# A change to a kernel

A Trainium2 kernel in raw Bass. Each change is traced through the code before it is run; then its result is given, and at the end why.

## The inputs

From the reference program:

~~~python
kernel_name = 'mk_flamingo_gated_d2_seqx_r8_46d15c'
~~~

The reference program's inputs, by name, type and shape:

~~~text
x: float32 [2, 256, 128]
ctx_1024: float32 [2, 512, 128]
mask_1x1xSxS2_bk0: bool [1, 1, 256, 512]
mask_BxSxS2_bk1: bool [2, 256, 512]
g_xattn: float32 [2]
g_ffn: float32 [2]
L0_xattn_Wq: float32 [128, 128]
L0_xattn_bq: float32 [128]
L0_xattn_Wk: float32 [128, 128]
L0_xattn_bk: float32 [128]
L0_xattn_Wv: float32 [128, 128]
L0_xattn_bv: float32 [128]
L0_xattn_Wo: float32 [128, 128]
L0_xattn_bo: float32 [128]
L0_ffn_weight: float32 [128, 128]
L1_xattn_W_Q: float32 [1024, 128]
L1_xattn_b_Q: float32 [1024]
L1_xattn_W_K: float32 [1024, 128]
L1_xattn_b_K: float32 [1024]
L1_xattn_W_V: float32 [1024, 128]
L1_xattn_b_V: float32 [1024]
L1_xattn_W_out: float32 [128, 1024]
L1_xattn_b_out: float32 [128]
L1_ffn_Wg: float32 [128, 32]
L1_ffn_W1: float32 [32, 128, 64]
L1_ffn_W2: float32 [32, 64, 128]
L1_ffn_W3: float32 [32, 128, 64]
L1_ffn_Ws1: float32 [128, 128]
L1_ffn_Ws2: float32 [128, 128]
L1_ffn_Ws3: float32 [128, 128]
~~~

## The kernel

This version passes the check below. Parts that the changes do not touch are left out, as marked.

~~~python
import concourse.bass as bass
from concourse import mybir
from contextlib import ExitStack
F32 = mybir.dt.float32
F32R = mybir.dt.float32r
BF16 = mybir.dt.bfloat16
U8 = mybir.dt.uint8
ALU = mybir.AluOpType
ACT = mybir.ActivationFunctionType
X = mybir.AxisListType.X
P = 128
B, SQ, SK = 2, 256, 512
TOK = B * SQ
NT = TOK // P
NC = B * SK // P
NQ = SQ // P
NK = SK // P
LN_EPS = 1e-5
COL, NCOLS = {}, 0
for _name, _n in (("bq0", 1), ("bk0", 1), ("bq00", 1), ("bk00", 1), ("bq1", 8), ("bk1", 8), ("gates", 4), ("lo_k", 1), ("lo_q", 1),
                  ("neg_half", 4), ("bv0", 1), ("bv1", 8)):
    COL[_name], NCOLS = slice(NCOLS, NCOLS + _n), NCOLS + _n
FAR = 1.7e38
EXPERTS, HID, TOP = 32, 64, 4
CAP = 4 * TOK * TOP // EXPERTS
PAIRS = EXPERTS // 2
HALVES = PAIRS + 1
LEAD = 6
NS, NP, NCOL = 3, 6, 8
NV = 4
NV1 = 3
NKQ = 3
class Block:
    def __init__(self, m, layer, b, g, first):
        self.m, self.layer, self.b, self.g, self.first = m, layer, b, g, first
        self.heads, self.width, self.depth = ((4, 32, 8), (2, 64, 64))[layer]
        self.groups = (4, 8)[layer]
        self.units = self.heads * NQ
        self.end = first + self.units
        last = layer == 1 and b == B - 1 and g == self.groups - 1
        self.mix_at = self.end + (1 if last else (2, 3)[layer])
        late = layer == 1 and b == B - 1 and g >= self.groups - 2
        self.copy_at = self.mix_at + (2 if layer == 1 and not late else 1)
        self.out_at = self.copy_at + (0 if last else 1)
def make_blocks():
    blocks, first = [], 0
    for layer in range(2):
        for b in range(B):
            for g in range((4, 8)[layer]):
                blocks.append(Block(len(blocks), layer, b, g, first))
                first = blocks[-1].end
    return blocks
BLOCKS = make_blocks()
TOTAL = BLOCKS[-1].end
EXPERTS_AT = TOTAL - 1
QUADS = PAIRS // 2
STEPS = QUADS + 1
LN01_AT = 6
L1_AT = BLOCKS[8].first
Y_DONE = {(k.layer, k.b): k.out_at + 1 for k in BLOCKS if k.g == k.groups - 1}
LATE_JOBS = {"ln": 7, "logits": 8, "rank": 11, "turn_gate": 14}
LATE_ROUTER = {3: (0, 1), 5: (3,), 9: (6, 10), 11: (11, 12)}
HIDDEN_AT = {e: (e,) for e in range(2 * STEPS)}
HIDDEN_AT.update({STEPS: (), STEPS + 1: (STEPS, STEPS + 1)})
JOB_BANKS = 4
TWO_BANKS_AT = 60
def make_plan():
    before = [("k", 0), ("ln", 0, 0), ("kn", 0), ("q", 0), ("qn", 0)]
    plan = {1: [("v0", 0)]}
    for k in BLOCKS[8:]:
        plan.setdefault(k.first - (14 if k.m == 9 else 12 if k.m == 10 else 13 if k.g or k.b else 15), []).append(("k", k.m))
        plan.setdefault(k.first - (12 if k.m == 8 else 11), []).append(("q", k.m))
    for n, name in enumerate(("kn", "qn", "v0")):
        plan.setdefault(LN01_AT + (7, 9, 15)[n], []).append((name, 1))
    for two in range(8):
        for half in range(2):
            plan.setdefault(BLOCKS[8 + 2 * two].first - 4 + 4 * half, []).append(("v1", two, half))
# ... lines 78 to 82 left out
        for o, job in ((1, ("turn_x", b)), (3, ("rotate", b)), (7, ("turn_xq", b)), (9, ("ffn", b)),
                       (14, ("ln", 2, b))):
            plan.setdefault(Y_DONE[0, b] + o, []).append(job)
    after = {}
# ... lines 87 to 110 left out
    after = {o: tuple(js) for o, js in after.items()}
    return before, plan, after, number, place, highs
BEFORE, PLAN, AFTER, NUMBER, PLACE, HIGHS = make_plan()
SECOND_BANK = next(j for j in PLACE if PLACE[j] == (1, 1))
MORE_ON_ACT = (36, 40, 42, 46, 48, 68, 70, 78, 80, 102, 110, 112)
GATE_SLOTS = 4
RING = 3
LAG = 3
WEIGHTS_AT = dict(zip((88, 90, 92, 94, 96, 98, 106, 107, 109, 110, 112, 113, 115, 116, 118, 119, 122, 123, 124, 125, 126, 127), range(22)))
WEIGHTS_LATER = {0: (22,), 1: (23, 24), 2: (25, 26)}
def on_act(u):
    return u % 2 == 1 or u in MORE_ON_ACT
SPLIT_AT = dict(zip((23, 33, 42, 49, 54, 58, 62, 66, 70, 74, 77, 80),
                    [("ctx", 0), ("ctx", 1)] + [("w1", g) for g in range(8)] + [("ctx", 2), ("ctx", 3)]))
EXPERT_PIECES = (slice(0, 6), slice(6, 12), slice(12, HALVES))
PIECES_FROM = 14
MASKS_AT = (16, 26, 35, 41)
VALUES_AT = {4: (0, (0, 1, 2, 3)), 28: (1, (0, 1)), 37: (1, (2, 3))}
def mixes(k):
    return k.b + 1 if k.layer == 0 else k.m - 5
def turns_of_stack0(m):
    return m // 4 + (1 if m % 4 else 0)
def turns_of_stack(m):
    return (m - 8) // NKQ + 1
def turn_home(u):
    return u % 3 if u < L1_AT else u % 2
def score_home(u):
    return u % 3 if u < L1_AT else (u + 1) % 2
def maxed_before(u):
    return max((v + 1 for v in range(u) if score_home(v) == score_home(u)), default=0)
def copies_before(i, u):
    return (u - i + 2) // 3
def unit(u):
    k = [k for k in BLOCKS if k.first <= u < k.end][0]
    return (k, *divmod(u - k.first, NQ))
def build(nc, a, out):
    ctx = ExitStack()
    with ctx:
        def sb(name, shape, dt=F32):
            return ctx.enter_context(nc.sbuf_tensor(name, shape, dt))
        def sem(name):
            return ctx.enter_context(nc.semaphore(name))
        bank = [ctx.enter_context(nc.psum_tensor(f"bank{i}", [P, 512], F32)) for i in range(8)]
# ... lines 154 to 158 left out
        u_bank, v_bank, moe_bank = (bank[0], bank[2]), (bank[1], bank[3], bank[5]), (bank[4], bank[7])
        ident = sb("ident", [P, P])
# ... lines 161 to 167 left out
        tanh_g = sb("tanh_g", [P, 4])
        warm = sb("warm", [P, 1])
        x_sb = sb("x_sb", [P, NT, P])
# ... lines 171 to 178 left out
        tmp = sb("tmp", [P, NQ, P])
# ... lines 180 to 246 left out
        def w1_part(n, g):
            return (w1_early if g < 4 else w1_late)[:, g % 4, n, :, :]
        def w1_values(n, g):
            return (w1_early if g < 4 else w1_late)[:, g % 4:g % 4 + 2, n, 2, :]
# ... lines 251 to 256 left out
        yT = tmp[:, :, :].rearrange("p t c -> p (t c)")
# ... lines 258 to 262 left out
        def expert_step(low, which, d):
            if d < QUADS:
                return homes[3 * d + which][:, 256 * low:256 * low + 256]
            c = 256 * (which % 2) + 128 * low
            return homes[3 * d + which // 2][:, c:c + 128]
        def expert_part(low, which, p):
            d, i = divmod(p, 2)
            return expert_step(low, which, d)[:, i * P:(i + 1) * P]
# ... lines 271 to 309 left out
        y_used = sem("y_used")
# ... lines 311 to 315 left out
        late_sc_ready = sem("late_sc_ready")
        sel_ready = sem("sel_ready")
        wgt_ready = sem("wgt_ready")
        gate_staged = sem("gate_staged")
        gate_loaded = [sem(f"gate_loaded{i}") for i in range(GATE_SLOTS)]
        u_ready = sem("u_ready")
        v_ready = sem("v_ready")
        silu_ready = sem("silu_ready")
        prod_ready = sem("prod_ready")
        hid_ready = sem("hid_ready")
        high_hid_ready = sem("high_hid_ready")
        low_hid_ready = sem("low_hid_ready")
        last_low_ready = sem("last_low_ready")
        weights_split = sem("weights_split")
        yT_ready = sem("yT_ready")
        y_turned = sem("y_turned")
        down_done = sem("down_done")
        stored = sem("stored")
        BY_DVE, BY_POOL = ((0, 0), (3, 1)), ((0, 1), (2, 0), (2, 1), (3, 0))
        LN = {(0, 0): 0, (0, 1): 1, (1, 0): 2, (2, 0): 3, (1, 1): 4, (2, 1): 5, (3, 0): 6, (3, 1): 7}
        def ln_tiles(n, b):
            return range(NQ * b, NQ * b + NQ)
        def normed_rows(n, b):
            return (xn_ready, NQ * (BY_DVE.index((n, b)) + 1)) if (n, b) in BY_DVE else (xn_by_pool, NQ * (BY_POOL.index((n, b)) + 1))
        def gated(e):
            return e + 1 - (e + 1) // STEPS
        def jobs_done(groups):
            return 1 + max(n for j, n in NUMBER.items() if (j[0] in ("k", "q") and j[1] - 16 in groups)
                           or (j[0] == "v1" and 2 * j[1] - 8 in groups))
        def freed(job):
            return job_free[PLACE[job][0]], PLACE[job][1] + 1
        staged_k = nc.dram_tensor("staged_k", (B, P, 2, SK), F32R, kind="Internal").ap()
        staged_gate = nc.dram_tensor("staged_gate", (B, PAIRS, 2, SQ), F32, kind="Internal").ap()
        staged_q = nc.dram_tensor("staged_q", (B, P, 4, SQ), F32R, kind="Internal").ap()
        block = ctx.enter_context(nc.Block())
        @block.sync
        def _(sp):
            sp.dma_start(x_sb[:, 0:NQ, :], a["x"][:, 0:NQ, :]).then_inc(ld["x0"], 16)
            sp.dma_start(ctxT[:, 0:SK], a["ctxT"][:, 0:SK]).then_inc(ld["ctx0"], 16)
            sp.dma_start(w0T[:, 0:2, :], a["w0T"][:, 0:2, :]).then_inc(ld["w0"], 16)
            sp.dma_start(fw[:, :], a["L0_ffn_weight"]).then_inc(ld["fw"], 16)
            sp.dma_start(m0_u8[:, :, :], a["mask0"]).then_inc(ld["m0"], 16)
            sp.dma_start(w0T[:, 2:4, :], a["w0T"][:, 2:4, :]).then_inc(ld["w0v"], 16)
            sp.dma_start(x_sb[:, NQ:NT, :], a["x"][:, NQ:NT, :]).then_inc(ld["x1"], 16)
            sp.dma_start(ctxT[:, SK:2 * SK], a["ctxT"][:, SK:2 * SK]).then_inc(ld["ctx1"], 16)
            sp.dma_start(bo0[:, :], a["L0_xattn_bo"].partition_broadcast(P)).then_inc(ld["bo0"], 16)
            sp.dma_start(had[:, :], a["hadamard"]).then_inc(ld["had"], 16)
            def stage_k0(b):
                sp.wait_ge(*freed(("kn", b)))
                for low, src in ((0, k1_high[:, b, :]), (1, k1_low[:, b, :])):
                    sp.dma_start(staged_k[b, :, low, :].bitcast(F32), src.bitcast(F32)).then_inc(k_staged[b], 16)
            def stage_q0(b):
                sp.wait_ge(*freed(("qn", b)))
                for low in range(2):
                    sp.dma_start(staged_q[b, :, low::2, :].bitcast(F32),
                                 q1_split[:, b, low, :].bitcast(F32).unsqueeze(1).to_broadcast([P, 2, SQ])).then_inc(q_staged[b], 16)
            def stack_k0(k):
                i, c = k.m % 4, 32 * k.g
                sp.wait_ge(k_staged[k.b], 32)
                if k.m >= 4:
                    sp.wait_ge(scored, BLOCKS[k.m - 4].end)
                sp.dma_start(k0[:, i, :].bitcast(F32),
                             staged_k[k.b, c:c + 32, :, :].bitcast(F32).rearrange("c j k -> (c j) k").unsqueeze(1)
                             .to_broadcast([64, 2, SK])).then_inc(stacked0[i], 16)
            def stack_q0(k):
                i, c = k.m % 4, 32 * k.g
                sp.wait_ge(q_staged[k.b], 32)
                if k.m >= 4:
                    sp.wait_ge(scored, BLOCKS[k.m - 4].end)
                for h in range(4):
                    sp.dma_start(q0[32 * h:32 * h + 32, i, h, :].bitcast(F32),
                                 staged_q[k.b, c + 8 * h:c + 8 * h + 8, :, :].bitcast(F32)
                                 .rearrange("c j q -> (c j) q")).then_inc(stacked0[i], 16)
# ... lines 389 to 405 left out
            def stack_k(k):
                i, s = k.m % 2, k.m % NKQ
                sp.wait_ge(*freed(("k", k.m)))
                sp.wait_ge(scored, BLOCKS[k.m - NKQ].end)
                for h in range(2):
                    sp.dma_start(k1_both[own[h], s, h, :].bitcast(F32), k1_low[own[h], i, :].bitcast(F32)).then_inc(k_stacked[s][h], 16)
                    sp.dma_start(k1_both[own[1 - h], s, h, :].bitcast(F32), k1_high[own[h], s, :].bitcast(F32)).then_inc(k_stacked[s][h], 16)
            def stack_q(k):
                i, s = k.m % 2, k.m % NKQ
                sp.wait_ge(high_ready, HIGHS["q", k.m])
                sp.wait_ge(scored, BLOCKS[k.m - NKQ].end)
                for h in range(2):
                    sp.dma_start(q1[own[h], s, h, :, :].bitcast(F32),
                                 q1_split[own[h], i, 0, :].bitcast(F32).unsqueeze(1).to_broadcast([64, 2, SQ])).then_inc(q_stacked[s][h], 16)
                    if h == 0:
                        sp.wait_ge(*freed(("q", k.m)))
                    sp.dma_start(q1_both[own[1 - h], s, h, :].bitcast(F32),
                                 q1_split[own[h], i, 1, :].bitcast(F32)).then_inc(q_stacked[s][h], 16)
# ... lines 424 to 429 left out
                            w, name, part = (we1, we3, we2)[n % 3], ("we1", "we3", "we2")[n % 3], EXPERT_PIECES[n // 3]
                            sp.wait_ge(job_done, NUMBER["out", B - 1] + 1)
                            sp.wait_ge(ctx_split, 2 * B)
                            sp.wait_ge(w1_split, 8)
                            sp.wait_ge(mask_ready[1], B * NQ)
                            sp.dma_start(w[:, part, :], a[name][:, part, :]).then_inc(ld[f"moe{n // 3}"], 16)
            def load_gates(b, d):
                n = b * QUADS + d
                if n >= GATE_SLOTS:
                    b_old, d_old = divmod(n - GATE_SLOTS, QUADS)
                    sp.wait_ge(hid_ready, b_old * STEPS + d_old + 1)
                for h in range(2):
                    sp.dma_start(gate_rows[n % GATE_SLOTS][own[h], :].rearrange("p (i t) -> p i t", i=2),
                                 staged_gate[b, 2 * d:2 * d + 2, h, :].partition_broadcast(HID)).then_inc(gate_loaded[n % GATE_SLOTS], 16)
            def store(b):
                sp.wait_ge(y_used, 3 + b)
                sp.dma_start(out.rearrange("b (t p) d -> p b t d", p=P)[:, b, :, :],
                             x_sb[:, NQ * b:NQ * b + NQ, :]).then_inc(stored, 16)
            sp.wait_ge(job_done, jobs_done(range(8)))
            for b in range(B):
                sp.wait_ge(*freed(("turn_gate", b)))
                sp.dma_start(staged_gate[b].rearrange("p h t -> (p h) t"), gateT[b]).then_inc(gate_staged, 16)
                sp.wait_ge(gate_staged, 16 * (b + 1))
                for d in range(QUADS):
                    load_gates(b, d)
            for b in range(B):
                store(b)
            sp.wait_ge(stored, 16 * B)
        @block.gpsimd
        def _(pool):
            late = [0]
            def publish_late(ins):
                late[0] += 1
                ins.then_inc(late_ready, 1)
                pool.wait_ge(late_ready, late[0])
            def power_of(n, b):
                pool.wait_ge(var_ready, LN[n, b] + 1)
                ts = ln_tiles(n, b)
                cols = slice(ts[0], ts[-1] + 1)
                pool.tensor_tensor(rstd[:, cols], veps[:, cols], neg_half[:, cols], ALU.pow).then_inc(rstd_ready, 1)
            def rows_of(n, b):
                if (n, b) in BY_POOL:
                    pool.wait_ge(rstd_ready, LN[n, b] + 1)
                    for i in ln_tiles(n, b):
                        pool.tensor_scalar(xn[:, i, :], x_sb[:, i, :], mv[:, i, 0:1], rstd[:, i:i + 1],
                                           ALU.subtract, ALU.mult).then_inc(xn_by_pool, 1)
            def rstd_of(n, b):
                power_of(n, b)
                rows_of(n, b)
            def norm(u):
                pool.wait_ge(recipped, u + 1)
                p = probs[:, u % NP, :]
                pool.tensor_scalar(p, p, rsum[:, u % NCOL:u % NCOL + 1], 1.0, ALU.mult, ALU.mult).then_inc(normed, 1)
            splits = [0]
            def split(high, low, full, ready):
                splits[0] += 1
                pool.tensor_scalar(high, full, 1.0, 1.0, ALU.mult, ALU.mult).then_inc(split_step, 1)
                pool.wait_ge(split_step, splits[0])
                pool.tensor_tensor(low, full, high.bitcast(F32), ALU.subtract).then_inc(ready, 1)
            def split_part(what, n):
                if what == "ctx":
                    if n % 2 == 0:
                        pool.wait_ge(ld[f"ctx{n // 2}"], 16)
                    c = slice(n * SQ, (n + 1) * SQ)
                    split(ctx_high[:, c], ctx_low[:, c], ctxT[:, c], ctx_split)
                else:
                    pool.wait_ge(ld["w1"], 16)
                    if n == 4:
                        pool.wait_ge(scored, TOTAL // 2)
                    split(w1_part(0, n), w1_part(1, n), w1_full[:, n, :, :], w1_split)
# ... lines 500 to 514 left out
            def low_hid(e):
                if e >= 2 * STEPS - 2:
                    return
                cols = 2 * SQ if e % STEPS < QUADS else SQ
                pool.wait_ge(high_hid_ready, e + 1)
                if e >= RING:
                    pool.wait_ge(down_done, e + 1 - RING)
                pool.tensor_tensor(hid_low[:, e % RING, 0:cols], hidT[:, e % RING, 0:cols], hid_high[:, e % RING, 0:cols].bitcast(F32),
                                   ALU.subtract).then_inc(low_hid_ready, 1)
# ... lines 524 to 530 left out
            pool.wait_ge(ld["m0"], 16)
            pool.tensor_scalar(mask0[:, :, :], m0_u8[:, :, :], FAR, -FAR, ALU.mult, ALU.add).then_inc(mask_ready[0], 1)
            publish_late(pool.memset(q0[:, 2:4, :, :].bitcast(F32), 0.0))
            publish_late(pool.memset(val[:, 1:NV, :, :], 0.0))
            def values(b, g):
                if b:
                    pool.wait_ge(mixed, g + 1)
                pool.wait_ge(*freed(("v0", b)))
                cols_of = [x[:, :, :].rearrange("p k (h j c) -> p k h j c", h=4, j=4)[:, :, :, g, :] for x in (val[:, g, :, :], v_flat)]
                pool.tensor_scalar(cols_of[0], cols_of[1], 1.0, 1.0, ALU.mult, ALU.mult).then_inc(val_ready, 1)
            def scale_bias(layer):
                pool.wait_ge(tanh_ready, 1)
                pool.wait_ge(*((ld["bo1"], 32) if layer else (ld["bo0"], 16)))
                bo = (bo0, bo1)[layer]
                pool.tensor_scalar(bo[:, :], bo[:, :], tanh_g[:, layer:layer + 1], 1.0, ALU.mult, ALU.mult).then_inc(bias_scaled, 1)
            def add_bias(layer, b):
                pool.wait_ge(bias_scaled, layer + 1)
                pool.wait_ge(*normed_rows(2 * layer, b))
                x = x_sb[:, NQ * b:NQ * b + NQ, :]
                pool.tensor_tensor(x, x, (bo0, bo1)[layer][:, :].unsqueeze(1).to_broadcast([P, NQ, P]), ALU.add).then_inc(biased, 1)
            for t in range(-LEAD, TOTAL):
                for b in range(B):
# ... lines 553 to 600 left out
        def _(act):
# ... lines 602 to 604 left out
            def exp(u):
                act.wait_ge(maxed, u + 1)
                if u >= NP:
                    act.wait_ge(turned, u - NP + 1)
                if u >= NCOL:
                    act.wait_ge(recipped, u - NCOL + 1)
                c = u % NCOL
                act.activation(probs[:, u % NP, :], masked[:, u % NS, :], ACT.Exp, scale=-1.0,
                               bias=neg_max[:, c:c + 1], accum_out=sums[:, c:c + 1]).then_inc(exped, 1)
            def copy_turned(u):
                k, h, qt = unit(u)
                act.wait_ge(turned, u + 1)
                if k.m >= 2:
                    act.wait_ge(mixed, k.m - 1)
                i = turn_home(u)
                act.activation(probsT[:, k.m % 2, h, :, qt * P:qt * P + P],
                               (turn_bank if k.layer else turn_bank0)[i][:, :].rearrange("p (k q) -> p k q", q=P),
                               ACT.Copy).then_inc((copied if k.layer else copied0)[i], 1)
            def mix_copy(k):
                n = mixes(k)
                act.wait_ge(mixed, k.m + 1)
                if n in (3, 4):
                    act.wait_ge(job_done, NUMBER["out", n - 3] + 1)
                elif n > 4:
                    act.wait_ge(projected_out, n - 4)
                bias = bv1[:, k.g:k.g + 1] if k.layer else bv0[:, 0:1]
                act.activation(mixT[:, n % 2, :], mix_bank[:, 0:SQ], ACT.Identity, bias=bias).then_inc(mix_copied, 1)
            def job(j):
                name, n = j[0], NUMBER[j]
                if name in ("v0", "v1", "ffn", "rank", "rotate", "out") or j == ("ln", 0, 0):
# ... lines 635 to 663 left out
                elif name == "ln":
                    ts = ln_tiles(*j[1:])
                    c = slice(ts[0] * P, (ts[-1] + 1) * P)
                    if j[1] == 2:
                        act.activation(x1_high[:, c], job_bank[:, 0:SQ], ACT.Copy).then_inc(x1_high_ready, 1)
                    elif j[1] == 3:
                        act.activation(xnT[:, 0, c], job_bank[:, 0:SQ], ACT.Copy).then_inc(half_done, 1)
                        act.activation(x1_high[:, c], job_bank[:, 0:SQ], ACT.Copy).then_inc(x1_high_ready, 1)
                    else:
                        act.activation(xnT[:, j[1] % 3, c], job_bank[:, 0:SQ], ACT.Copy).then_inc(free, 1)
                elif name == "turn_x":
                    act.activation(xnT[:, 1, j[1] * SQ:(j[1] + 1) * SQ], job_bank[:, 0:SQ], ACT.Copy).then_inc(free, 1)
                elif name == "turn_fw":
                    act.activation(fwT[:, :], job_bank[:, 0:P], ACT.Copy).then_inc(free, 1)
                elif name == "turn_xq":
                    act.activation(xqT[:, :], job_bank[:, 0:SQ], ACT.Copy).then_inc(free, 1)
                elif name == "logits":
                    if j[1]:
# ... lines 682 to 693 left out
                elif name == "turn_gate":
                    act.activation(gateT[j[1]], job_bank[0:EXPERTS, 0:SQ], ACT.Copy).then_inc(free, 1)
            act.wait_ge(warm_ready, 1)
            act.activation(warm[:, :], warm[:, :], ACT.Exp)
            act.wait_ge(ld["cols"], 16)
            for j in BEFORE:
                job(j)
            act.activation(tanh_g[:, :], gates[:, :], ACT.Tanh).then_inc(tanh_ready, 1)
            def attend(t):
                for k in BLOCKS:
                    if t == k.copy_at and (k.layer or k.g == 3):
                        mix_copy(k)
                for j in PLAN.get(t - 1, ()):
                    job(j)
                if 0 <= t + LEAD - 2 < TOTAL:
                    exp(t + LEAD - 2)
                if 0 <= t - 1 < TOTAL and on_act(t - 1):
                    copy_turned(t - 1)
            for t in range(-LEAD, EXPERTS_AT):
                attend(t)
                if t == EXPERTS_AT - 1:
                    act.activation(warm[:, :], warm[:, :], ACT.Silu)
            def high_hid(e):
                cols = 2 * SQ if e % STEPS < QUADS else SQ
                act.wait_ge(hid_ready, e + 1)
                if e >= RING:
                    act.wait_ge(down_done, e + 1 - RING)
                act.activation(hid_high[:, e % RING, 0:cols], hidT[:, e % RING, 0:cols], ACT.Copy).then_inc(high_hid_ready, 1)
            def copy_y(b):
                act.wait_ge(down_done, (b + 1) * STEPS)
                if b:
                    act.wait_ge(y_turned, b)
                act.activation(yT, moe_bank[b][:, 0:SQ], ACT.Copy).then_inc(yT_ready, 1)
            for b in range(B):
                for p in range(HALVES):
                    e, n = b * STEPS + p // 2, b * HALVES + p
                    if b == 0 and p % 2 == 0:
                        attend(EXPERTS_AT + p)
                        attend(EXPERTS_AT + p + 1)
                    if p % 2 == 0:
                        wide = 2 * SQ if p < PAIRS else SQ
                        act.wait_ge(u_ready, e + 1)
                        if e >= 2:
                            act.wait_ge(hid_ready, e - 1)
                        act.activation(silu[:, e % 2, 0:wide], u_bank[e % 2][:, 0:wide], ACT.Silu).then_inc(silu_ready, 1)
                        if n + 1 == LATE_JOBS["ln"]:
                            job(("ln", 3, 1))
                        if n == LATE_JOBS["logits"] + 2:
                            job(("logits", 1))
                        if n == LATE_JOBS["turn_gate"] - 2:
                            job(("turn_gate", 1))
                        for done in HIDDEN_AT.get(e - 1, ()):
                            high_hid(done)
                    if n == HALVES + 7:
                        copy_y(0)
            high_hid(2 * STEPS - 1)
            copy_y(1)
        @block.vector
        def _(dve):
            steps = [0]
            def step(ins):
                steps[0] += 1
                ins.then_inc(dve_step, 1)
                dve.wait_ge(dve_step, steps[0])
            def steps_of(instructions):
                for ins in instructions:
                    steps[0] += 1
                    ins.then_inc(dve_step, 1)
                dve.wait_ge(dve_step, steps[0])
            def ln_stats(n, b):
                ts = ln_tiles(n, b)
                steps_of([dve.bn_stats(stats[:, t, :], x_sb[:, t, :]) for t in ts])
                steps_of([dve.bn_aggr(mv[:, t, :], stats[:, t, :]) for t in ts])
                cols = slice(ts[0], ts[-1] + 1)
                dve.tensor_scalar(veps[:, cols], mv[:, cols, 1], LN_EPS, None, ALU.add).then_inc(var_ready, 1)
            def ln_norm(n, b):
                dve.wait_ge(rstd_ready, LN[n, b] + 1)
                for t in ln_tiles(n, b):
                    dve.tensor_scalar(xn[:, t, :], x_sb[:, t, :], mv[:, t, 0:1], rstd[:, t:t + 1],
                                      ALU.subtract, ALU.mult).then_inc(xn_ready, 1)
            def add_y(layer, b, gate):
                x = x_sb[:, NQ * b:NQ * b + NQ, :]
                y = (job_banks[PLACE["out", b][0]][:, 0:SQ] if layer == 0 else moe_bank[0][:, 0:SQ] if layer == 2
                     else y_bank[:, b * SQ:b * SQ + SQ]).rearrange("p (t c) -> p t c", c=P)
                used, n = freed(("out", b)) if layer == 0 else (y_used, 2 * layer + b - 1)
                if layer < 2:
                    dve.wait_ge(biased, (1, 2, 3, 4)[2 * layer + b])
                dve.scalar_tensor_tensor(out=x, in0=y, scalar=tanh_g[:, gate:gate + 1], in1=x,
                                         op0=ALU.mult, op1=ALU.add).then_inc(used, 1)
                dve.wait_ge(used, n)
            def mask_max(u):
                k, h, qt = unit(u)
                dve.wait_ge(scored, u + 1)
                if u >= NS:
                    dve.wait_ge(exped, u - NS + 1)
                mask = mask0[:, qt, :] if k.layer == 0 else mask1[:, k.b, qt, :]
                c = u % NCOL
                dve.tensor_tensor_reduce(out=masked[:, u % NS, :], in0=score_bank[score_home(u)][:, :], in1=mask,
                                         scale=-float(k.depth) ** -0.5, scalar=3.0e38, op0=ALU.add, op1=ALU.min,
                                         accum_out=neg_max[:, c:c + 1]).then_inc(maxed, 1)
            def recip(u):
                c = u % NCOL
                dve.wait_ge(exped, u + 1)
                if u >= NCOL:
                    dve.wait_ge(normed, u - NCOL + 1)
                dve.reciprocal(rsum[:, c:c + 1], sums[:, c:c + 1]).then_inc(recipped, 1)
            def copy_turned(u):
                k, h, qt = unit(u)
                dve.wait_ge(turned, u + 1)
                if k.m >= 2:
                    dve.wait_ge(mixed, k.m - 1)
                i = turn_home(u)
                dve.tensor_copy(probsT[:, k.m % 2, h, :, qt * P:qt * P + P],
                                (turn_bank if k.layer else turn_bank0)[i][:, :]
                                .rearrange("p (k q) -> p k q", q=P)).then_inc((copied if k.layer else copied0)[i], 1)
            def job(j):
                name, n = j[0], NUMBER[j]
                job_bank, free = job_banks[PLACE[j][0]], job_free[PLACE[j][0]]
                if name == "v0":
                    dve.wait_ge(job_done, n + 1)
                    if j[1]:
                        dve.wait_ge(val_ready, 4)
                    dve.tensor_copy(v_flat, job_bank[:, :].rearrange("p (k c) -> p k c", k=NK)).then_inc(free, 1)
                elif name in ("kn", "qn"):
                    dve.wait_ge(high_ready, HIGHS[j])
                    if name == "kn":
                        low, bank_in, bias, high = k1_low[:, j[1], :], job_bank[:, :], bk0, k1_high[:, j[1], :]
                    else:
                        low, bank_in, bias, high = q1_split[:, j[1], 1, :], job_bank[:, 0:SQ], bq0, q1_split[:, j[1], 0, :]
                    dve.scalar_tensor_tensor(out=low, in0=bank_in, scalar=bias[:, 0:1], in1=high.bitcast(F32),
                                             op0=ALU.add, op1=ALU.subtract).then_inc(free, 1)
                elif name == "v1":
                    two, half = j[1:]
                    dve.wait_ge(job_done, n + 1)
                    if two >= 1:
                        dve.wait_ge(mixed, 8 if two < NV1 else 8 + 2 * (two - NV1 + 1))
                    dve.tensor_copy(val1[:, two % NV1, 2 * half:2 * half + 2, :],
                                    job_bank[:, :].rearrange("p (k c) -> p k c", k=2)).then_inc(free, 1)
                elif name == "ln" and j[1] >= 2:
                    dve.wait_ge(x1_high_ready, 2 * (j[1] - 2) + j[2] + 1)
                    c = slice(j[2] * SQ, (j[2] + 1) * SQ)
                    dve.tensor_tensor(x1_low[:, c], job_bank[:, 0:SQ], x1_high[:, c].bitcast(F32), ALU.subtract).then_inc(free, 1)
                elif name in ("k", "q"):
                    k = BLOCKS[j[1]]
                    i, row = k.m % 2, slice(k.g, k.g + 1)
                    if k.layer == 0:
                        dve.wait_ge(high_ready, HIGHS[j])
                        if name == "k":
                            dve.scalar_tensor_tensor(out=k0[:, 0, :], in0=job_bank[:, :], scalar=bk00[:, 0:1], in1=high_k.bitcast(F32),
                                                     op0=ALU.add, op1=ALU.add).then_inc(free, 1)
                            return
                        return
                    dve.wait_ge(high_ready, HIGHS[j])
                    if name == "k":
                        if k.m < 10:
                            dve.wait_ge(k_staged[k.m - 8], 32)
                        else:
                            for h in range(2):
                                dve.wait_ge(k_stacked[(k.m - 2) % NKQ][h], 32 * turns_of_stack(k.m - 2))
                        low, bank_in, bias, high = k1_low[:, i, :], job_bank[:, :], bk1, k1_high[:, k.m % NKQ, :]
                    else:
                        if k.m < 10:
                            dve.wait_ge(q_staged[k.m - 8], 32)
                        else:
                            for h in range(2):
                                dve.wait_ge(q_stacked[(k.m - 2) % NKQ][h], 32 * turns_of_stack(k.m - 2))
                        low, bank_in, bias, high = q1_split[:, i, 1, :], job_bank[:, 0:SQ], bq1, q1_split[:, i, 0, :]
                    dve.scalar_tensor_tensor(out=low, in0=bank_in, scalar=bias[:, row], in1=high.bitcast(F32),
                                             op0=ALU.add, op1=ALU.subtract).then_inc(free, 1)
            def first_rows():
                j = ("ln", 0, 0)
                dve.wait_ge(job_done, NUMBER[j] + 1)
                dve.tensor_copy(xnT[:, 0, 0:SQ], job_banks[PLACE[j][0]][:, 0:SQ]).then_inc(job_free[PLACE[j][0]], 1)
            def query0(h):
                i, r = PLACE["q", 0][0], slice(32 * h, 32 * h + 32)
                ins = dve.scalar_tensor_tensor(out=q0[r, 0, h, :], in0=job_banks[i][r, 0:SQ], scalar=bq00[r, 0:1],
                                               in1=high_q[r, :].bitcast(F32), op0=ALU.add, op1=ALU.add)
                ins.then_inc(q0_ready if h < 3 else job_free[i], 1)
# ... lines 872 to 957 left out
            def router(b, o):
# ... lines 959 to 990 left out
                if o == (12 if b else 14):
# ... lines 992 to 996 left out
                    dve.scalar_tensor_tensor(out=kept[:, :, :], in0=rank, scalar=float(CAP),
                                             in1=sel_b[:, NQ * b:NQ * b + NQ, :],
                                             op0=ALU.is_lt, op1=ALU.mult).then_inc(free, 1)
                    dve.wait_ge(*freed(("rank", b)))
                    if b:
                        dve.wait_ge(late_sc_ready, 1)
# ... lines 1003 to 1044 left out
            def multiply(e):
                if e % STEPS == QUADS:
                    return
                v = v_bank[e % 3][:, :]
                dve.wait_ge(silu_ready, e + 1)
                dve.wait_ge(v_ready, e + 1)
                dve.tensor_tensor(v, v, silu[:, e % 2, :], ALU.mult).then_inc(prod_ready, 1)
# ... lines 1052 to 1064 left out
            for b in range(B):
                for p in range(HALVES):
# ... lines 1067 to 1073 left out
                        multiply(e)
                        for done in HIDDEN_AT[e]:
                            hidden(done)
                    if b == 0:
                        t = EXPERTS_AT + p
                        if 0 <= t - 1 < TOTAL and not on_act(t - 1):
                            copy_turned(t - 1)
                    if n == HALVES + 9:
                        dve.wait_ge(y_turned, 1)
                        add_y(2, 0, 3)
            for e, cols in ((2 * STEPS - 2, 2 * SQ), (2 * STEPS - 1, SQ)):
                dve.wait_ge(high_hid_ready, e + 1)
                dve.wait_ge(down_done, e + 1 - RING)
                dve.tensor_tensor(hid_low[:, e % RING, 0:cols], hidT[:, e % RING, 0:cols], hid_high[:, e % RING, 0:cols].bitcast(F32),
                                  ALU.subtract).then_inc(last_low_ready, 1)
            dve.wait_ge(y_turned, 2)
            add_y(2, 1, 3)
        @block.tensor
        def _(pe):
            def turn_tiles(dst, tiles, rows=P):
                for t, src in enumerate(tiles):
                    ins = pe.transpose(dst[0:rows, t * P:t * P + P], src, ident[:, :])
                return ins
            def three(dst, high, low, moving_high, moving_low):
                pe.matmul(dst, high, moving_high, start=True, stop=False)
                pe.matmul(dst, high, moving_low, start=False, stop=False)
                return pe.matmul(dst, low, moving_high, start=False, stop=True)
            def job(j):
                name, (i, before) = j[0], PLACE[j]
                job_bank = job_banks[i]
                if before:
                    pe.wait_ge(job_free[i], before)
                if j == SECOND_BANK:
                    pe.wait_ge(maxed, L1_AT - 1)
                if name in ("k", "q"):
                    k = BLOCKS[j[1]]
                    if k.layer == 1:
                        pe.wait_ge(w1_split, k.g + 1)
                        high, low = (w1_part(n, k.g)[:, 0 if name == "q" else 1, :] for n in range(2))
                        if name == "q":
# ... lines 1114 to 1116 left out
                            pe.matmul(job_bank[:, 0:SQ], high, x1_high[:, c], start=False, stop=False)
                            pe.wait_ge(*freed(("ln", 2, k.b)))
                            ins = pe.matmul(job_bank[:, 0:SQ], high, x1_low[:, c], start=False, stop=True)
                        else:
# ... lines 1121 to 1126 left out
                    if name == "q":
                        pe.wait_ge(*freed(("ln", 0, 0)))
                        ins = pe.matmul(job_bank[:, 0:SQ], w00T[:, 0, :], xnT[:, 0, 0:SQ], start=True, stop=True)
                    else:
# ... lines 1131 to 1136 left out
                elif name == "qn":
                    pe.wait_ge(*freed(("ln", 0, j[1])))
                    ins = pe.matmul(job_bank[:, 0:SQ], w0T[:, 0, :], xnT[:, 0, j[1] * SQ:j[1] * SQ + SQ], start=True, stop=True)
                elif name == "v0":
# ... lines 1141 to 1161 left out
                elif name == "turn_x":
                    pe.wait_ge(*freed(("out", j[1])))
                    ins = turn_tiles(job_bank, [x_sb[:, t, :] for t in ln_tiles(1, j[1])])
                elif name == "rotate":
                    pe.wait_ge(ld["had"], 16)
                    pe.wait_ge(*freed(("turn_x", j[1])))
                    b = j[1]
                    for t in range(NQ):
# ... lines 1170 to 1177 left out
                elif name == "ffn":
                    pe.wait_ge(*freed(("turn_fw",)))
                    pe.wait_ge(*freed(("turn_xq", j[1])))
                    for t in range(NQ):
                        ins = pe.matmul(job_bank[:, t * P:t * P + P], xqT[:, t * P:t * P + P], fwT[:, :], start=True, stop=True)
                elif name == "logits":
                    pe.wait_ge(ld["wg"], 16)
                    pe.wait_ge(half_done, 2 * j[1] + 1)
                    if j[1]:
                        pe.wait_ge(y_used, 2)
                    for t in range(NQ):
                        c = j[1] * SQ + t * P
# ... lines 1190 to 1228 left out
            def turn(u):
                pe.wait_ge(normed, u + 1)
                i = turn_home(u)
                if u < L1_AT:
                    if u >= 3:
                        pe.wait_ge(copied0[i], u // 3)
                elif u < L1_AT + 2:
                    pe.wait_ge(copied0[i], copies_before(i, L1_AT))
                else:
                    pe.wait_ge(copied[i], (u - L1_AT) // 2)
                turn_tiles((turn_bank0 if u < L1_AT else turn_bank)[i], [probs[:, u % NP, n * P:n * P + P] for n in range(NK)]).then_inc(turned, 1)
# ... lines 1240 to 1264 left out
            def project_out(k):
                n = mixes(k)
                pe.wait_ge(mix_copied, n)
                if k.g == 0:
                    pe.wait_ge(ld["bo1"], 32)
                    if k.b:
                        pe.wait_ge(y_used, 1)
                    else:
                        pe.wait_ge(copied0[2], copies_before(2, L1_AT))
# ... lines 1274 to 1279 left out
            def keep_busy(n):
                for _ in range(n):
                    pe.matmul(mix_bank[:, 0:SQ], val[:, 0, 0, :], val[:, 0, 0:2, :], start=True, stop=True)
            pe.wait_ge(late_ready, 1)
            keep_busy(4)
            for j in BEFORE:
                if j[0] == "ln":
                    pe.wait_ge(ld["ident"], 16)
                job(j)
                keep_busy({"q": 1, "qn": 1}.get(j[0], 0))
# ... lines 1290 to 1311 left out
            def up(e, which, out, ready):
                b, d = divmod(e, STEPS)
                c = slice(b * SQ, b * SQ + SQ)
                if b == 0:
                    pe.wait_ge(weights_split, 3 * d + which + 1)
                if which == 0 and e >= 2:
                    pe.wait_ge(silu_ready, e - 1)
                if which == 1 and e >= 3:
                    pe.wait_ge(hid_ready, e - 2)
                for i, p in enumerate(range(2 * d, min(2 * d + 2, HALVES))):
                    ins = three(out[e % len(out)][:, i * SQ:(i + 1) * SQ], expert_part(0, which, p), expert_part(1, which, p),
                                x1_high[:, c], x1_low[:, c])
                ins.then_inc(ready, 1)
            def down(e, part):
                b, d = divmod(e, STEPS)
                if part != "low":
                    if e == 0:
                        pe.wait_ge(mix_copied, mixes(BLOCKS[-1]))
                    if d == 0 and b:
                        pe.wait_ge(wgt_ready, 2)
                    if b == 0:
                        pe.wait_ge(weights_split, 3 * d + 3)
                    pe.wait_ge(high_hid_ready, e + 1)
                if part != "high":
                    pe.wait_ge(*((low_hid_ready, e + 1) if e < 2 * STEPS - 2 else (last_low_ready, e + 3 - 2 * STEPS)))
                y = moe_bank[b][:, 0:SQ]
                for i, p in enumerate(range(2 * d, min(2 * d + 2, HALVES))):
                    high, low = (hid[:, e % RING, i * SQ:(i + 1) * SQ] for hid in (hid_high, hid_low))
                    w_high, w_low = expert_part(0, 2, p), expert_part(1, 2, p)
                    if part != "low":
                        pe.matmul(y, w_high, high, start=(p == 0), stop=False, skip_group_check=True)
                        pe.matmul(y, w_low, high, start=False, stop=False, skip_group_check=True)
                    if part != "high":
                        ins = pe.matmul(y, w_high, low, start=False, stop=(p == PAIRS), skip_group_check=True)
                if part != "high":
                    ins.then_inc(down_done, 1)
            def turn_y(b):
                pe.wait_ge(yT_ready, b + 1)
                if b:
                    pe.wait_ge(y_used, 3)
                turn_tiles(moe_bank[0], [tmp[:, t, :] for t in range(NQ)]).then_inc(y_turned, 1)
            for b in range(B):
                for p in range(HALVES):
                    e, n = b * STEPS + p // 2, b * HALVES + p
                    if b == 0:
                        attend(EXPERTS_AT + p)
                    if n == 0:
                        pe.wait_ge(maxed, TOTAL)
                        pe.wait_ge(*freed(("ln", 3, 0)))
                    if n == 2:
                        pe.wait_ge(copied[0], (TOTAL - L1_AT) // 2)
                    if n == 3:
                        pe.wait_ge(copied[1], (TOTAL - L1_AT) // 2)
                    if p % 2 == 0:
                        up(e, 0, u_bank, u_ready)
                    if n == HALVES:
                        down(QUADS - LAG, "both")
                    if p % 2 or p == PAIRS:
                        up(e, 1, v_bank, v_ready)
                        for done in HIDDEN_AT.get(e - LAG, ()):
                            if done != QUADS - LAG:
                                down(done, "both")
                    if n == HALVES + 9:
                        turn_y(0)
                    for j in AFTER.get(n, ()):
                        if j == ("ln", 3, 1):
                            pe.wait_ge(*freed(("logits", 0)))
                        job(j)
            for e in range(2 * STEPS - LAG, 2 * STEPS - 2):
                down(e, "both")
            for part in ("high", "low"):
                for e in range(2 * STEPS - 2, 2 * STEPS):
                    down(e, part)
            turn_y(1)
def lay_out(inputs, np):
    f = {n: np.asarray(v) for n, v in inputs.items()}
    new = {}
    new["x"] = f["x"].reshape(NT, P, P).transpose(1, 0, 2)
    new["ctxT"] = f["ctx_1024"].reshape(B * SK, P).T
    new["mask0"] = f["mask_1x1xSxS2_bk0"].reshape(NQ, P, SK).transpose(1, 0, 2)
    new["mask1"] = f["mask_BxSxS2_bk1"].reshape(B, NQ, P, SK).transpose(2, 0, 1, 3)
    w00T = np.empty((P, 2, P), np.float32)
    for i, n in enumerate(("L0_xattn_Wq", "L0_xattn_Wk")):
# ... lines 1395 to 1434 left out
def kernel(**inputs):
# ... lines 1436 to 1441 left out
    def give(name, array):
        arrays[f"in_{name}"] = array
        args[name] = nc.dram_tensor(f"in_{name}", array.shape, _mybir.dt.from_np(array.dtype), kind="ExternalInput").ap()
    for name, array in lay_out(inputs, _np).items():
        give(name, _np.ascontiguousarray(array))
    out = nc.dram_tensor("out_0", (2, 256, 128), _mybir.dt.float32, kind="ExternalOutput").ap()
# ... lines 1448 to 1451 left out
~~~

## The check

Each version is built for the chip and then run in the instruction-level simulator with its race detector on. The run must end, and the outputs must be finite and agree with the reference within bounds. A version can fail by a data race, a semaphore race, a deadlock, NaN or inf, wrong values, a read of memory that it has not written, or a refusal by the build. The simulator fills memory that was never written with NaN and refuses most reads of bytes that still belong to an earlier tile.

## Change 1, to the kernel above

~~~diff
--- before.py
+++ after.py
@@ -58,8 +58,8 @@
 LN01_AT = 6
 L1_AT = BLOCKS[8].first
 Y_DONE = {(k.layer, k.b): k.out_at + 1 for k in BLOCKS if k.g == k.groups - 1}
-LATE_JOBS = {"ln": 7, "logits": 8, "rank": 11, "turn_gate": 14}
-LATE_ROUTER = {3: (0, 1), 5: (3,), 9: (6, 10), 11: (11, 12)}
+LATE_JOBS = {"ln": 8, "logits": 9, "rank": 11, "turn_gate": 14}
+LATE_ROUTER = {3: (0, 1), 5: (3,), 10: (6, 10), 11: (11, 12)}
 HIDDEN_AT = {e: (e,) for e in range(2 * STEPS)}
 HIDDEN_AT.update({STEPS: (), STEPS + 1: (STEPS, STEPS + 1)})
 JOB_BANKS = 4
@@ -328,6 +328,7 @@
         last_low_ready = sem("last_low_ready")
         weights_split = sem("weights_split")
         yT_ready = sem("yT_ready")
+        second_yT_ready = sem("second_yT_ready")
         y_turned = sem("y_turned")
         down_done = sem("down_done")
         stored = sem("stored")
@@ -442,9 +443,13 @@
                     sp.dma_start(gate_rows[n % GATE_SLOTS][own[h], :].rearrange("p (i t) -> p i t", i=2),
                                  staged_gate[b, 2 * d:2 * d + 2, h, :].partition_broadcast(HID)).then_inc(gate_loaded[n % GATE_SLOTS], 16)
             def store(b):
-                sp.wait_ge(y_used, 3 + b)
-                sp.dma_start(out.rearrange("b (t p) d -> p b t d", p=P)[:, b, :, :],
-                             x_sb[:, NQ * b:NQ * b + NQ, :]).then_inc(stored, 16)
+                if b == 0:
+                    sp.wait_ge(y_used, 3)
+                    sp.dma_start(out.rearrange("b (t p) d -> p b t d", p=P)[:, b, :, :],
+                                 x_sb[:, NQ * b:NQ * b + NQ, :]).then_inc(stored, 16)
+                else:
+                    sp.wait_ge(y_used, 4)
+                    sp.dma_start(out[b, 0:P, :], x_sb[:, NQ * b, :]).then_inc(stored, 16)
             sp.wait_ge(job_done, jobs_done(range(8)))
             for b in range(B):
                 sp.wait_ge(*freed(("turn_gate", b)))
@@ -454,7 +459,7 @@
                     load_gates(b, d)
             for b in range(B):
                 store(b)
-            sp.wait_ge(stored, 16 * B)
+            sp.wait_ge(stored, 16 * (B + 1))
         @block.gpsimd
         def _(pool):
             late = [0]
@@ -723,7 +728,10 @@
                 act.wait_ge(down_done, (b + 1) * STEPS)
                 if b:
                     act.wait_ge(y_turned, b)
-                act.activation(yT, moe_bank[b][:, 0:SQ], ACT.Copy).then_inc(yT_ready, 1)
+                if b == 0:
+                    act.activation(yT, moe_bank[b][:, 0:SQ], ACT.Copy).then_inc(yT_ready, 1)
+                else:
+                    act.activation(yT[:, 0:P], moe_bank[b][:, 0:P], ACT.Copy).then_inc(yT_ready, 1)
             for b in range(B):
                 for p in range(HALVES):
                     e, n = b * STEPS + p // 2, b * HALVES + p
@@ -736,9 +744,9 @@
                         if e >= 2:
                             act.wait_ge(hid_ready, e - 1)
                         act.activation(silu[:, e % 2, 0:wide], u_bank[e % 2][:, 0:wide], ACT.Silu).then_inc(silu_ready, 1)
-                        if n + 1 == LATE_JOBS["ln"]:
+                        if n == LATE_JOBS["ln"]:
                             job(("ln", 3, 1))
-                        if n == LATE_JOBS["logits"] + 2:
+                        if n == LATE_JOBS["logits"] + 1:
                             job(("logits", 1))
                         if n == LATE_JOBS["turn_gate"] - 2:
                             job(("turn_gate", 1))
@@ -748,6 +756,8 @@
                         copy_y(0)
             high_hid(2 * STEPS - 1)
             copy_y(1)
+            act.wait_ge(y_used, 5)
+            act.dma_start(out[1, P:SQ, :], x_sb[:, NQ + 1, :]).then_inc(stored, 16)
         @block.vector
         def _(dve):
             steps = [0]
@@ -1086,8 +1096,13 @@
                 dve.wait_ge(down_done, e + 1 - RING)
                 dve.tensor_tensor(hid_low[:, e % RING, 0:cols], hidT[:, e % RING, 0:cols], hid_high[:, e % RING, 0:cols].bitcast(F32),
                                   ALU.subtract).then_inc(last_low_ready, 1)
-            dve.wait_ge(y_turned, 2)
-            add_y(2, 1, 3)
+            dve.wait_ge(down_done, 2 * STEPS)
+            dve.tensor_copy(yT[:, P:SQ], moe_bank[1][:, P:SQ]).then_inc(second_yT_ready, 1)
+            for t in range(NQ):
+                x = x_sb[:, NQ + t, :]
+                dve.wait_ge(y_turned, 2 + t)
+                dve.scalar_tensor_tensor(out=x, in0=moe_bank[0][:, t * P:t * P + P], scalar=tanh_g[:, 3:4], in1=x,
+                                         op0=ALU.mult, op1=ALU.add).then_inc(y_used, 1)
         @block.tensor
         def _(pe):
             def turn_tiles(dst, tiles, rows=P):
@@ -1349,7 +1364,13 @@
                 pe.wait_ge(yT_ready, b + 1)
                 if b:
                     pe.wait_ge(y_used, 3)
-                turn_tiles(moe_bank[0], [tmp[:, t, :] for t in range(NQ)]).then_inc(y_turned, 1)
+                if b == 0:
+                    turn_tiles(moe_bank[0], [tmp[:, t, :] for t in range(NQ)]).then_inc(y_turned, 1)
+                else:
+                    for t in range(NQ):
+                        if t:
+                            pe.wait_ge(second_yT_ready, 1)
+                        pe.transpose(moe_bank[0][:, t * P:t * P + P], tmp[:, t, :], ident[:, :]).then_inc(y_turned, 1)
             for b in range(B):
                 for p in range(HALVES):
                     e, n = b * STEPS + p // 2, b * HALVES + p
@@ -1366,6 +1387,9 @@
                         up(e, 0, u_bank, u_ready)
                     if n == HALVES:
                         down(QUADS - LAG, "both")
+                    if n == LATE_JOBS["ln"]:
+                        pe.wait_ge(*freed(("logits", 0)))
+                        job(("ln", 3, 1))
                     if p % 2 or p == PAIRS:
                         up(e, 1, v_bank, v_ready)
                         for done in HIDDEN_AT.get(e - LAG, ()):
@@ -1374,9 +1398,8 @@
                     if n == HALVES + 9:
                         turn_y(0)
                     for j in AFTER.get(n, ()):
-                        if j == ("ln", 3, 1):
-                            pe.wait_ge(*freed(("logits", 0)))
-                        job(j)
+                        if j != ("ln", 3, 1):
+                            job(j)
             for e in range(2 * STEPS - LAG, 2 * STEPS - 2):
                 down(e, "both")
             for part in ("high", "low"):
~~~

### Trace

1. Hunks, in diff order.
- `LATE_JOBS` moves `ln` from 7 to 8 and `logits` from 8 to 9. `LATE_ROUTER` moves steps 6 and 10 from trip 9 to 10.
- New semaphore `second_yT_ready`.
- `store(1)` writes only rows 0 to 127, on `y_used` 4. The final wait becomes `stored` 48.
- `copy_y(1)` on Act covers only `yT[:, 0:P]` from `moe_bank[1][:, 0:P]`.
- Act takes `("ln", 3, 1)` at n=8 and `("logits", 1)` at n=10, then issues a DMA of `out[1, P:SQ, :]` after `y_used` 5.
- DVE tail copies `moe_bank[1][:, P:SQ]` into `yT[:, P:SQ]`, then adds two 128-column tiles from `moe_bank[0]`.
- PE `turn_y(1)` becomes two transposes, each incrementing `y_turned`.
- PE issues `("ln", 3, 1)` at n=8, after `up(e, 0)`, and skips it in the `AFTER` loop.

2. Late job numbers. Is `("ln", 3, 1)` still issued once, and in order? `AFTER`'s construction is left out. If it places jobs by `LATE_JOBS`, the entry is at n=8, is skipped there and is issued by the new branch; `logits` follows at n=9. Trip 8 has p even and not 16, so no `up(e, 1)` stands between the two places. The printed order ln, logits, rank (11), turn_gate (14) is unchanged. The moved wait on `freed(("logits", 0))` goes along with the job.

3. Does Act hang at n=8? e=4. Act waits `u_ready` 5 and `hid_ready` 3, runs Silu, then takes the ln job. PE at n=8 issues `up(4, 0)`, needing `silu_ready` 3, which Act gave at e=2. Then PE issues ln. At n=9 `up(4, 1)` needs `hid_ready` 2 and `down(1)` needs `high_hid_ready` 2, both from earlier trips. None needs an Act instruction after the ln job.

4. Logits at n=9: PE waits `half_done` 3. Act's ln job at n=8 supplies its increment before Act reaches `high_hid(3)`. Act's job at n=10 (`LATE_JOBS["logits"] + 1`) is on an even trip, so it runs; PE has issued the logits in trip 9. The DVE router at 10 then follows. DVE's own call of the ln job lies in left-out lines; whether at 7 or 8, Act's n=8 needs only `hid_ready` 3, that is `hidden(2)`, which belongs to an earlier step. No cycle appears in the printed lines.

5. The `y_used` counts. Layer 1 gives 1 and 2, `add_y(2, 0, 3)` gives 3. The two new adds give 4 and 5. Both come from DVE; the Trainium skill's PSUM page calls that queue strict FIFO, and the t=1 add also waits `y_turned` 3. So `store(1)` at 4 sees tile 0 and Act's DMA at 5 sees tile 1. The rows split as 0 to 127 and 128 to 255, matching `x_sb` tiles 2 and 3. Three DMAs add 48 to `stored`, and only the full total is waited on. Act is an allowed issuing engine.

6. The `yT` halves. `yT` is `tmp` flattened, so `yT[:, P:SQ]` is `tmp[:, 1, :]`. Could DVE overwrite it while `turn_y(0)` still reads? DVE waited `y_turned` 1 at n = HALVES+9, before the tail. PE waits `yT_ready` 2 before tile 0 and `second_yT_ready` 1 before tile 1, so both tiles are written before they are read. The writer of the source, `moe_bank[1]`, is closed by `down_done` 18 on both engines.

7. Two engines on `moe_bank[1]`. Act reads columns 0 to 127 and DVE reads 128 to 255. Act starts after `down_done` 18 (and `y_turned` 1); DVE starts after `down_done` 18. No line orders one read after the other. The bytes are disjoint and both are reads, but the bank and all four quadrants coincide. The Trainium skill's PSUM page says ScalarE and VectorE reading one bank × quadrant at once raise `PSUM_COLLISION`, even at disjoint columns. This is an exposed pair, though a detector might treat reads leniently.

8. Two engines on `moe_bank[0]`. PE runs `pe.transpose(moe_bank[0][:, 0:128], tmp[:, 0, :], ...)`, and `y_turned` becomes 2. DVE passes `dve.wait_ge(y_turned, 2)` and reads `moe_bank[0][:, 0:128]` into the t=0 add. PE meanwhile passes `pe.wait_ge(second_yT_ready, 1)` and writes `moe_bank[0][:, 128:256]`.

What orders PE's second write against DVE's first read? `second_yT_ready` is incremented by the copy in front of the t=0 add, so it does not cover that add. PE's `y_used` 3 was given by the batch-0 add. No wait on `y_used` 4 stands in front of the second transpose. The read and the write are therefore unordered.

9. Does the schedule bring them together? The two `yT` copies are equal in size and start from the same `down_done`. If DVE's copy is done by the time tile 0 is transposed, PE goes straight on to tile 1 while DVE starts the add released by tile 0. The second transpose starts just as the first read starts. Columns 0 to 127 and 128 to 255 of fp32 are bytes 0 to 511 and 512 to 1023, one 2 KiB bank, on all 128 partitions.

10. Could disjoint columns excuse it? The PSUM page states that TensorE writes against VectorE reads collide per bank × quadrant, not per address. The kernel itself keeps to that: `project_out` for `k.b` waits `y_used` 1, although batch 1 uses other columns of `y_bank` than the batch-0 add reads. The old `turn_y(1)` issued both transposes under one increment, and DVE read only after both; the change removes that separation.

11. Remaining legality: DVE's copy and adds read one PSUM tensor each and write fp32 SBUF at equal start partitions. The [128, 128] shapes agree in the adds, DMAs and transposes. Values would be right if the accesses were kept apart.

12. Weighing. The late-job move is closed by the printed lines except for the unseen plan. The tail holds two unordered same-bank pairs: Act and DVE reads of `moe_bank[1]`, and, stronger, the PE write against the DVE read of `moe_bank[0]`, which the schedule nearly lines up. The forecast is a PSUM bank conflict; the remaining doubt is whether disjoint columns are let through.

Verdict before the run: it fails with a data race (chance of passing: 36 in 100).

### Result

The version failed with a data race.

~~~text
PsumBankConflict: PSUM bank conflict (core 0): Activation READ(bank7) and the earlier DVE READ(bank7) both use PSUM bank 7, partitions 0-31, and nothing orders them: the earlier instruction is DVE instruction #652 and engine Activation is only synchronized with DVE instructions through #651.
Prior Instruction I-3541 : DVE TensorCopy wait:S[down_done]>=18 out=[dt.float32@tmp_set+128:[[256, 128], [1, 128]]] in=[dt.float32@bank7_set+128:[[512, 128], [1, 128]]]  update:S[second_yT_ready]++1
Current Instruction I-2092 : ACT Activation wait:S[y_turned]>=1 out=[dt.float32@tmp_set:[[256, 128], [1, 128]]] in=[dt.float32@bank7_set:[[512, 128], [1, 128]], 0, 1, 0] func=ActivationFunctionType.Copy  update:S[yT_ready]++1
~~~

## Trying a fix

Step 7 found it: `bank7` is `moe_bank[1]`, DVE #652 is the `yT[:, P:SQ]` copy, and Activation, synchronized through #651, runs `copy_y(1)`. The repair orders these reads. Step 8's unordered pair on `moe_bank[0]` is the same slip and is mended too.

~~~diff
--- before.py
+++ after.py
@@ -1098,9 +1098,10 @@
                                   ALU.subtract).then_inc(last_low_ready, 1)
             dve.wait_ge(down_done, 2 * STEPS)
+            dve.wait_ge(yT_ready, 2)
             dve.tensor_copy(yT[:, P:SQ], moe_bank[1][:, P:SQ]).then_inc(second_yT_ready, 1)
             for t in range(NQ):
                 x = x_sb[:, NQ + t, :]
                 dve.wait_ge(y_turned, 2 + t)
-                dve.scalar_tensor_tensor(out=x, in0=moe_bank[0][:, t * P:t * P + P], scalar=tanh_g[:, 3:4], in1=x,
+                dve.scalar_tensor_tensor(out=x, in0=moe_bank[t][:, t * P:t * P + P], scalar=tanh_g[:, 3:4], in1=x,
                                          op0=ALU.mult, op1=ALU.add).then_inc(y_used, 1)
         @block.tensor
@@ -1371,5 +1372,5 @@
                         if t:
                             pe.wait_ge(second_yT_ready, 1)
-                        pe.transpose(moe_bank[0][:, t * P:t * P + P], tmp[:, t, :], ident[:, :]).then_inc(y_turned, 1)
+                        pe.transpose(moe_bank[t][:, t * P:t * P + P], tmp[:, t, :], ident[:, :]).then_inc(y_turned, 1)
             for b in range(B):
                 for p in range(HALVES):
~~~

`yT_ready` 2 puts Act's read before DVE's. Tile 1 now goes to `moe_bank[1]`, which PE overwrites only after `yT_ready` 2 and `second_yT_ready` 1, so both copies are finished; the first add then reads `moe_bank[0]` alone. No wait closes a cycle, since `copy_y(1)` needs only `down_done` 18 and `y_turned` 1. The remaining risk is a left-out use of bank 7 or a further fault behind this one. Chance of passing: 88 in 100.

The patched version passed the check.

The pass confirms that with Act's read of `moe_bank[1]` ordered before DVE's the conflict is gone; the patched version was not run on a chip. This cures the fault and gives up only the overlap of the two copies. The wait on `down_done` 18 in front of the new wait is now redundant. The move of tile 1 to `moe_bank[t]` was not run alone, so no run proves its need.

## Why change 1 failed

Disjoint columns do not help: by the message and the Trainium skill's PSUM page, the unit is bank × 32-partition quadrant, reads against reads included. Before change 1, one Activation copy read both halves, so no second engine read the down result.

A chip could give wrong data if the reads overlap: the page measures such reads raising `PSUM_COLLISION`, with readers mostly getting wrong data. This kernel was not run on a chip.

The trace in hindsight. Step 7 holds the reported pair, and its doubt, "a detector might treat reads leniently", is settled: it does not. Step 12 calls the other pair "stronger, the PE write against the DVE read of `moe_bank[0]`"; the run stopped at the pair of reads, whose copies are released before either transpose of batch 1. The pair of steps 8 to 10 is named by no run; the patched version lacks it, since the tiles lie in separate banks. Step 4's "Act's n=8 needs only `hid_ready` 3" is false of the whole trip: it also waits `u_ready` 5, and its `high_hid(3)` waits `hid_ready` 4 and `down_done` 1. Steps 2 and 4 rest on left-out lines.

To carry over. When two of TensorE, ScalarE and VectorE use the same PSUM tensor, as in an evacuation split between ScalarE and VectorE, check that waits order the accesses or that they lie in different banks or quadrants; two unordered reads by different engines still conflict on disjoint columns of one bank and quadrant.
